# A change to a kernel

A Trainium2 kernel in Tile for eight cores. Each change is traced through the code before it is run; then its result is given, and at the end why.

## The inputs

From the reference program:

~~~python
kernel_name = 'mk_seq_postln_d1_jaxref_r4_5cb9ad'
_drawn_inputs = setup_float32
def setup_float32(seed: int=0):
    np.random.seed(seed)
    _w = jnp.asarray
    def _L0_attn_setup():
        import jax, jax.numpy as jnp
        import numpy as np
        B, S, E, H = (2, 512, 256, 16)
        D = E // H
        key = jax.random.key(0)
        ks = jax.random.split(key, 8)
        hidden_states = jax.random.normal(ks[0], (B, S, E), dtype=jnp.float32)
        Wq = jax.random.normal(ks[1], (E, E), dtype=jnp.float32) * 0.02
        Wk = jax.random.normal(ks[2], (E, E), dtype=jnp.float32) * 0.02
        Wv = jax.random.normal(ks[3], (E, E), dtype=jnp.float32) * 0.02
        bq = jnp.zeros((E,), jnp.float32)
        bk = jnp.zeros((E,), jnp.float32)
        bv = jnp.zeros((E,), jnp.float32)
        eye = jnp.eye(E, dtype=jnp.float32)
        Wfq = eye + jax.random.normal(ks[4], (E, E), dtype=jnp.float32) * 0.02
        Wfk = eye + jax.random.normal(ks[5], (E, E), dtype=jnp.float32) * 0.02
        bfq = jnp.zeros((E,), jnp.float32)
        bfk = jnp.zeros((E,), jnp.float32)
        return dict(hidden_states=hidden_states, Wq=Wq, bq=bq, Wk=Wk, bk=bk, Wv=Wv, bv=bv, Wfq=Wfq, bfq=bfq, Wfk=Wfk, bfk=bfk)
    _L0_attn_in = _L0_attn_setup()
    def _L0_ffn_setup():
        import jax, jax.numpy as jnp
        import numpy as np
        B, S, D, T = (4, 1024, 256, 8)
        key = jax.random.key(0)
        k1, k2, k3, k4 = jax.random.split(key, 4)
        x = jax.random.normal(k1, (B, S, D), dtype=jnp.float32)
        tile_sigs = jax.random.normal(k2, (T, D), dtype=jnp.float32)
        bound = 1.0 / np.sqrt(D)
        W = jax.random.uniform(k3, (T, D, D), minval=-bound, maxval=bound, dtype=jnp.float32)
        b = jax.random.uniform(k4, (T, D), minval=-bound, maxval=bound, dtype=jnp.float32)
        return {'x': x, 'tile_sigs': tile_sigs, 'W': W, 'b': b}
    _L0_ffn_in = _L0_ffn_setup()
    _d = {'L0_attn_hidden_states': _L0_attn_in['hidden_states'], 'L0_attn_Wq': _L0_attn_in['Wq'], 'L0_attn_bq': _L0_attn_in['bq'], 'L0_attn_Wk': _L0_attn_in['Wk'], 'L0_attn_bk': _L0_attn_in['bk'], 'L0_attn_Wv': _L0_attn_in['Wv'], 'L0_attn_bv': _L0_attn_in['bv'], 'L0_attn_Wfq': _L0_attn_in['Wfq'], 'L0_attn_bfq': _L0_attn_in['bfq'], 'L0_attn_Wfk': _L0_attn_in['Wfk'], 'L0_attn_bfk': _L0_attn_in['bfk'], 'L0_ffn_tile_sigs': _L0_ffn_in['tile_sigs'], 'L0_ffn_W': _L0_ffn_in['W'], 'L0_ffn_b': _L0_ffn_in['b']}
    _x0 = _d['L0_attn_hidden_states']
    _d['L0_attn_hidden_states'] = jax.random.normal(jax.random.fold_in(jax.random.key(0), 1), (4, 1024, 256), dtype=_x0.dtype)
    del _x0
    return _d
def setup_float32(seed=0):
    import zlib
    import numpy as np
    out = dict(_drawn_inputs(seed))
    spreads = {'L0_attn_bq': (0.0, 0.8),
     'L0_attn_bk': (0.0, 0.723),
     'L0_attn_bv': (0.0, 0.1),
     'L0_attn_bfq': (0.0, 0.414),
     'L0_attn_bfk': (0.0, 0.8)}
    factors = {'L0_attn_Wq': 3.13, 'L0_attn_Wfq': 3.15}
    for name, (base, spread) in spreads.items():
        noise = np.random.default_rng([zlib.crc32(name.encode()), seed]).standard_normal(out[name].shape)
        drawn = base * np.exp(spread * noise) if base else spread * noise
        out[name] = jnp.asarray(drawn.astype(out[name].dtype))
    for name, factor in factors.items():
        out[name] = (out[name] * factor).astype(out[name].dtype)
    return out
def setup_inputs():
    return {k: jnp.asarray(v).astype(jnp.bfloat16) for k, v in setup_float32(0).items()}
~~~

## The kernel

This version passes the check below.

~~~python
from contextlib import ExitStack
import concourse.bass as bass
from concourse import mybir
from concourse.libnrt import PhysicalAddress, logical_to_physical_core_id
from concourse.replica_groups import get_dma_mask_from_physical
ACT = mybir.ActivationFunctionType
ALU = mybir.AluOpType
AX = mybir.AxisListType
ET = mybir.EngineType
F32 = mybir.dt.float32
BF = mybir.dt.bfloat16
U32 = mybir.dt.uint32
EPS = 1e-5
PSUM = bass.MemoryType.PSUM
GROUPS = [list(range(8))]
def input_shard_spec():
    return {"L0_attn_hidden_states": (("core_a", "core_b"), "hbm", None)}
def kernel(tc, ins, outs):
    nc = tc.nc
    x_d = ins["L0_attn_hidden_states"]
    out_d = outs[0]
    pe, dve, act, pool = nc.tensor, nc.vector, nc.scalar, nc.gpsimd
    with (
        tc.tile_pool(name="const", bufs=1) as cp,
        tc.tile_pool(name="small", bufs=4) as sp,
        tc.tile_pool(name="xmp", bufs=4) as xp,
        tc.tile_pool(name="ps", bufs=8, space=PSUM) as ps,
        ExitStack() as es,
    ):
        def bank(shape, dt=F32):
            return ps.tile(shape, dt, name="b")
        wfk = cp.tile([128, 2, 256], BF, name="wfk")
        wk = cp.tile([128, 2, 256], BF, name="wk")
        x = cp.tile([128, 4, 256], BF, name="x")
        wv = cp.tile([128, 2, 256], BF, name="wv")
        wfq = cp.tile([128, 2, 256], BF, name="wfq")
        wq = cp.tile([128, 2, 256], BF, name="wq")
        wx = cp.tile([128, 8, 2, 256], BF, name="wx")
        bcol = cp.tile([128, 2, 2], BF, name="bcol")
        brow = cp.tile([128, 512], BF, name="brow")
        bvcol = cp.tile([128, 2], BF, name="bvcol")
        sig = cp.tile([8, 256], BF, name="sig")
        bx = cp.tile([128, 256], BF, name="bx")
        every = cp.tile([128, 4, 8, 256], BF, name="every")
        kvx = cp.tile([128, 2, 136], BF, name="kvx")
        ident = cp.tile([128, 128], BF, name="ident")
        ones = cp.tile([128, 512], BF, name="ones")
        dve.memset(ones[:], 1.0)
        dve.memset(brow[:], 0.0)
        dve.memset(bx[:], 0.0)
        rm = lambda n: ins[n][:, :].rearrange("(o p) m -> p o m", p=128)
        cm = lambda n: ins[n][:, :].rearrange("(p c) e -> p c e", c=2)
        xv = x_d[:, :, :].flatten().rearrange("(p j f) -> p j f", p=128, j=4)
        with tc.manual_schedule(engines={ET.Pool, ET.SP}):
            pool.memset(ident[:], 0.0)
            pool.affine_select(out=ident[:], in_=ident[:], compare_op=ALU.not_equal, fill=1.0, base=0, pattern=[[-1, 128]], channel_multiplier=1)
            nc.scalar.preload_act_table_set("natural_log_exp_and_others")
            nc.sync.dma_start(out=wfk[:], in_=rm("L0_attn_Wfk"))
            nc.scalar.dma_start(out=wk[:], in_=cm("L0_attn_Wk"))
            nc.sync.dma_start(out=x[:], in_=xv)
            nc.scalar.dma_start(out=wv[:], in_=rm("L0_attn_Wv"))
            nc.sync.dma_start(out=bcol[:, :, 0], in_=ins["L0_attn_bk"][:].rearrange("(p c) -> p c", c=2))
            nc.sync.dma_start(out=wfq[:], in_=rm("L0_attn_Wfq"))
            nc.sync.dma_start(out=wq[:], in_=cm("L0_attn_Wq"))
            pool.dma_start(out=brow[0:1, 0:256], in_=ins["L0_attn_bfk"][:].unsqueeze(0))
            pool.dma_start(out=bcol[:, :, 1], in_=ins["L0_attn_bq"][:].rearrange("(p c) -> p c", c=2))
            pool.dma_start(out=brow[0:1, 256:512], in_=ins["L0_attn_bfq"][:].unsqueeze(0))
            pool.dma_start(out=sig[:], in_=ins["L0_ffn_tile_sigs"][:, :])
            pool.dma_start(out=bvcol[:], in_=ins["L0_attn_bv"][:].rearrange("(c p) -> p c", p=128))
            pool.dma_start(out=bx[0:8, :], in_=ins["L0_ffn_b"][:, :])
            for h in range(4):
                nc.sync.dma_start(
                    out=wx[:, 2 * h : 2 * h + 2], in_=ins["L0_ffn_W"][2 * h : 2 * h + 2, :, :].rearrange("t (c p) e -> p t c e", p=128)
                )
        cc = es.enter_context(tc.collective(replica_groups=GROUPS, shared_outs=[kvx[:], every[:]], sems=5))
        bm = cp.tile([128, 136], BF, name="bm")
        pool.memset(bm[:], 1.0)
        bmv = bm[:, 0:128].rearrange("p (h d) -> p h d", d=16)
        bm8 = bm[:, 128:136]
        pool.affine_select(out=bm8, in_=bm8, compare_op=ALU.is_ge, fill=0.0, base=0, pattern=[[-16, 8]], channel_multiplier=1)
        pool.affine_select(out=bm8, in_=bm8, compare_op=ALU.is_ge, fill=0.0, base=15, pattern=[[16, 8]], channel_multiplier=-1)
        pool.affine_select(out=bmv, in_=bmv, compare_op=ALU.is_ge, fill=0.0, base=0, pattern=[[-16, 8], [0, 16]], channel_multiplier=1)
        pool.affine_select(out=bmv, in_=bmv, compare_op=ALU.is_ge, fill=0.0, base=15, pattern=[[16, 8], [0, 16]], channel_multiplier=-1)
        pidx = cp.tile([128, 1], F32, name="pidx")
        pool.iota(pidx[:], pattern=[[0, 1]], base=0, channel_multiplier=1, allow_small_or_imprecise_dtypes=True)
        inv128 = cp.tile([128, 128], BF, name="inv128")
        inv256 = cp.tile([128, 128], BF, name="inv256")
        epst = cp.tile([128, 1], F32, name="epst")
        cen0 = cp.tile([128, 128], BF, name="cen0")
        cen1 = cp.tile([128, 128], BF, name="cen1")
        xT = cp.tile([128, 2, 512], BF, name="xT")
        wfkT = cp.tile([128, 2, 256], BF, name="wfkT")
        wfqT = cp.tile([128, 2, 256], BF, name="wfqT")
        rhsk = cp.tile([128, 2, 512], BF, name="rhsk")
        rhsq = cp.tile([128, 2, 256], BF, name="rhsq")
        biask = cp.tile([128, 256], BF, name="biask")
        bvc = cp.tile([128, 2], BF, name="bvc")
        biasq = cp.tile([128, 256], BF, name="biasq")
        ek = cp.tile([128, 4, 256], BF, name="ek")
        va = cp.tile([128, 4, 2, 129], BF, name="va")
        kvo = cp.tile([128, 2, 136], BF, name="kvo")
        eq = cp.tile([128, 4, 256], BF, name="eq")
        qT = cp.tile([128, 2, 512], BF, name="qT")
        sgn = cp.tile([8, 256], BF, name="sgn")
        sgnT = cp.tile([128, 2, 8], BF, name="sgnT")
        sgnc = cp.tile([128, 2, 8], BF, name="sgnc")
        attn = cp.tile([128, 4, 256], BF, name="attn")
        attnT = cp.tile([128, 2, 512], BF, name="attnT")
        xcT = cp.tile([128, 2, 512], BF, name="xcT")
        sq = cp.tile([128, 2, 512], BF, name="sq")
        idxB = cp.tile([128, 512], BF, name="idxB")
        stdB = cp.tile([128, 512], F32, name="stdB")
        oh = cp.tile([128, 512], BF, name="oh")
        z = cp.tile([128, 4, 256], BF, name="z")
        HS = [slice(0, 256), slice(256, 512)]
        cen = [cen0, cen1]
        def js(j):
            return slice(j * 128, (j + 1) * 128)
        def filler(n, cols=512):
            for _ in range(n):
                pe.matmul(junk[:, 0:cols], ones[:, 0:128], ones[:, 0:cols], start=True, stop=True)
        def wT(src, strided, split):
            p = [bank([128, 256], BF) for _ in range(2)] if split else bank([128, 2, 256], BF)
            for c in range(2):
                for o in range(2):
                    blk = src[:, o, bass.DynSlice(c, 128, 2)] if strided else src[:, o, js(c)]
                    pe.transpose(p[c][:, js(o)] if split else p[:, c, js(o)], blk, ident[:])
            return p
        def product(w, wfT, split):
            p = [bank([128, 256]) for _ in range(2)] if split else bank([128, 2, 256])
            for i in range(2):
                for c in range(2):
                    pe.matmul(p[i][:] if split else p[:, i, :], w[:, c, js(i)], wfT[:, c, :], start=c == 0, stop=c == 1)
            return p
        def bias_mm(row, col, wfT):
            p = bank([128, 256])
            pe.matmul(p[:], ones[:, 0:128], row, start=True, stop=False)
            for c in range(2):
                pe.matmul(p[:], bcol[:, c, col : col + 1].to_broadcast([128, 128]), wfT[:, c, :], start=False, stop=c == 1)
            return p
        pk, nmk, zk, rz = [None] * 4, [None] * 4, [None] * 4, [None] * 4
        pv_ = [None] * 2
        def k_mm(j):
            pk[j] = bank([128, 256])
            for c in range(2):
                pe.matmul(pk[j][:], xT[:, c, js(j)], rhsk[:, c, 0:256], start=c == 0, stop=False)
            pe.matmul(pk[j][:], inv128[:], biask[:], start=False, stop=True)
        def v_mm(h):
            pv_[h] = bank([128, 2, 256])
            for jj in range(2):
                for c in range(2):
                    pe.matmul(pv_[h][:, jj, :], xT[:, c, js(2 * h + jj)], rhsk[:, c, 256:512], start=c == 0, stop=c == 1)
        def k_max(j):
            nmk[j] = sp.tile([128, 1], F32, name="nm")
            dve.tensor_reduce(nmk[j][:], pk[j][:], AX.X, ALU.max, negate=True)
        def k_exp(j):
            zk[j] = sp.tile([128, 1], F32, name="zk")
            act.activation(ek[:, j, :], pk[j][:], ACT.Exp, bias=nmk[j][:], accum_out=zk[j][:])
        def k_rz(j):
            rz[j] = sp.tile([128, 1], F32, name="rz")
            dve.reciprocal(rz[j][:], zk[j][:])
            pool.tensor_copy(va[:, j, :, 128], rz[j][:].to_broadcast([128, 2]))
        def v_scale(j, eng):
            src = pv_[j // 2][:, j % 2].rearrange("p (g d) -> p g d", g=2)
            if eng == "v":
                dve.tensor_scalar(va[:, j, :, 0:128], src, rz[j][:], None, ALU.mult)
            else:
                act.activation(va[:, j, :, 0:128], src, ACT.Copy, scale=rz[j][:])
        def kv_mm(kv, j):
            for g in range(2):
                pe.matmul(kv[:, g, 0:129], ek[:, j, js(g)], va[:, j, g, :], start=j == 0 and g == 0, stop=j == 3 and g == 1)
        pq, nmq = [None] * 4, [None] * 4
        def q_mm(j):
            pq[j] = bank([128, 256])
            for c in range(2):
                pe.matmul(pq[j][:], xT[:, c, js(j)], rhsq[:, c, :], start=c == 0, stop=False)
            pe.matmul(pq[j][:], inv128[:], biasq[:], start=False, stop=True)
        def q_max(j):
            nmq[j] = sp.tile([128, 1], F32, name="nm")
            dve.tensor_reduce(nmq[j][:], pq[j][:], AX.X, ALU.max, negate=True)
        def q_exp(j):
            act.activation(eq[:, j, :], pq[j][:], ACT.Exp, bias=nmq[j][:])
        def q_T(h):
            p = bank([128, 2, 256], BF)
            for jj in range(2):
                for g in range(2):
                    pe.transpose(p[:, g, js(jj)], eq[:, 2 * h + jj, js(g)], ident[:])
            return p
        def q_evac(h, p):
            dve.tensor_copy(qT[:, :, HS[h]], p[:])
        cx, xc, sc = [None] * 4, [None] * 2, [None] * 2
        def ctx(j, src):
            if src is kvo:
                cx[j] = bank([128, 2, 136])
            for g in range(2):
                pe.matmul(cx[j][:, g, :], qT[:, g, js(j)], src[:, g, :], start=src is kvo and g == 0, stop=src is kvx and g == 1)
        def xc_x(h):
            xc[h] = bank([128, 2, 256])
            for c in range(2):
                for i in range(2):
                    pe.matmul(xc[h][:, c, :], cen[c ^ i][:], xT[:, i, HS[h]], start=i == 0 and c == 0, stop=False)
                pe.matmul(xc[h][:, c, :], ident[:], bvc[:, c : c + 1].to_broadcast([128, 256]), start=False, stop=False)
        def scores_x(h):
            sc[h] = bank([128, 2, 10])
            for jj in range(2):
                for c in range(2):
                    pe.matmul(sc[h][:, jj, 0:8], xT[:, c, js(2 * h + jj)], sgnc[:, c, :], start=c == 0 and jj == 0, stop=False)
                    pe.matmul(sc[h][:, jj, 0:8], bvcol[:, c : c + 1].to_broadcast([128, 128]), sgnc[:, c, :], start=False, stop=False)
        def attn_out(h):
            rd = sp.tile([128, 2, 2, 8], F32, name="rd")
            for jj in range(2):
                dve.reciprocal(rd[:, jj], cx[2 * h + jj][:, :, 128:136])
            for jj in range(2):
                dve.tensor_tensor(
                    attn[:, 2 * h + jj, :].rearrange("p (g h d) -> p g h d", g=2, d=16),
                    cx[2 * h + jj][:, :, 0:128].rearrange("p g (h d) -> p g h d", d=16),
                    rd[:, jj].unsqueeze(3).to_broadcast([128, 2, 8, 16]),
                    ALU.mult,
                )
        def attn_T(h):
            p = bank([128, 2, 256], BF)
            for jj in range(2):
                for c in range(2):
                    pe.transpose(p[:, c, js(jj)], attn[:, 2 * h + jj, js(c)], ident[:])
            act.copy(attnT[:, :, HS[h]], p[:])
        def scores_attn(h):
            for jj in range(2):
                for c in range(2):
                    pe.matmul(sc[h][:, jj, 0:8], attnT[:, c, js(2 * h + jj)], sgnc[:, c, :], start=False, stop=c == 1 and jj == 1)
        def xc_attn(h):
            for c in range(2):
                for i in range(2):
                    pe.matmul(xc[h][:, c, :], cen[c ^ i][:], attnT[:, i, HS[h]], start=False, stop=i == 1 and c == 1)
        def xc_out(h):
            act.copy(xcT[:, :, HS[h]], xc[h][:])
        def route(h):
            mi = sp.tile([128, 2, 8], U32, name="mi")
            mx = sp.tile([128, 2, 8], F32, name="mx")
            for jj in range(2):
                dve.max(mx[:, jj], sc[h][:, jj, 0:8])
            for jj in range(2):
                dve.max_index(mi[:, jj, :], mx[:, jj], sc[h][:, jj, 0:8])
            di = sp.tile([128, 2, 128], BF, name="di")
            dve.tensor_tensor(di[:], ident[:].unsqueeze(1).to_broadcast([128, 2, 128]), mi[:, :, 0:1].to_broadcast([128, 2, 128]), ALU.mult)
            return di
        def route_out(h, di):
            pi = bank([128, 256])
            pe.matmul(pi[:], ones[:, 0:128], di[:], start=True, stop=True)
            act.copy(idxB[:, HS[h]], pi[:])
        def std(h):
            act.activation(sq[:, :, HS[h]], xc[h][:], ACT.Square)
            pv = bank([128, 256])
            for c in range(2):
                pe.matmul(pv[:], inv256[:], sq[:, c, HS[h]], start=c == 0, stop=c == 1)
            for jj in range(2):
                for c in range(2):
                    pe.matmul(sc[h][:, jj, 8:9], sq[:, c, js(2 * h + jj)], inv256[:, 0:1], start=c == 0, stop=c == 1)
            return pv
        def std_out(h, pv):
            lv = sp.tile([128, 256], F32, name="lvB")
            act.activation(lv[:], pv[:], ACT.Ln, bias=epst[:])
            act.activation(stdB[:, HS[h]], lv[:], ACT.Exp, scale=0.5)
        def onehot(h):
            dve.scalar_tensor_tensor(oh[:, HS[h]], idxB[:, HS[h]], pidx[:], stdB[:, HS[h]], ALU.is_equal, ALU.mult)
            e2 = sp.tile([128, 2], F32, name="e2")
            dve.tensor_scalar(e2[:], sc[h][:, :, 8], EPS, EPS, ALU.add, ALU.mult)
            return e2
        mks = {}
        def mask(h, t):
            if t < 8:
                mks[h, t] = xp.tile([128, 256], BF, name="mk")
                dve.tensor_scalar(mks[h, t][:], idxB[:, HS[h]], float(t), None, ALU.is_equal)
        def masked(h, t):
            xm = xp.tile([128, 2, 256], BF, name="xm")
            dve.tensor_tensor(xm[:], xcT[:, :, HS[h]], mks[h, t][:].unsqueeze(1).to_broadcast([128, 2, 256]), ALU.mult)
            return xm
        def ffn_begin(h):
            pz = [bank([128, 256]) for _ in range(2)]
            for jj in range(2):
                for c in range(2):
                    pe.matmul(pz[jj][:, js(c)], xcT[:, c, js(2 * h + jj)], ident[:], start=c == 0, stop=False)
            return pz
        def ffn_expert(pz, t, xm):
            for jj in range(2):
                for c in range(2):
                    pe.matmul(pz[jj][:], xm[:, c, js(jj)], wx[:, t, c, :], start=False, stop=False)
        def ffn_end(h, pz):
            for jj in range(2):
                pe.matmul(pz[jj][:], oh[:, js(2 * h + jj)], bx[:], start=False, stop=True)
        def ln2(h, pz, e2, eng):
            mv = sp.tile([128, 2, 2], F32, name="mv2")
            rs = sp.tile([128, 2], F32, name="rs2")
            st = sp.tile([128, 2, 6], F32, name="st2")
            for jj in range(2):
                dve.bn_stats(st[:, jj], pz[jj][:])
            for jj in range(2):
                dve.bn_aggr(mv[:, jj], st[:, jj])
            lv = sp.tile([128, 2], F32, name="lv")
            for jj in range(2):
                act.activation(lv[:, jj : jj + 1], mv[:, jj, 1:2], ACT.Ln, bias=e2[:, jj : jj + 1])
            act.activation(rs[:], lv[:], ACT.Exp, scale=-0.5)
            nmr = sp.tile([128, 2], F32, name="nmr")
            if eng == "v":
                dve.scalar_tensor_tensor(nmr[:, 0:1], mv[:, 0, 0:1], -1.0, rs[:, 0:1], ALU.mult, ALU.mult)
                act.activation(z[:, 2 * h], pz[0][:], ACT.Identity, scale=rs[:, 0:1], bias=nmr[:, 0:1])
                dve.tensor_scalar(z[:, 2 * h + 1], pz[1][:], mv[:, 1, 0:1], rs[:, 1:2], ALU.subtract, ALU.mult)
            else:
                dve.scalar_tensor_tensor(nmr[:], mv[:, :, 0], -1.0, rs[:], ALU.mult, ALU.mult)
                for jj in range(2):
                    act.activation(z[:, 2 * h + jj], pz[jj][:], ACT.Identity, scale=rs[:, jj : jj + 1], bias=nmr[:, jj : jj + 1])
        out_v = out_d[:, :, :].flatten().rearrange("(r p j f) -> j p r f", r=8, p=128, j=4)
        def emit(j):
            inc = cc.remote_dma_broadcast_einops(every[:, j], z[:, j, :], remote_sem=cc.sems[j], repeat="R p f -> S p R f")
            cc.wait_inc(cc.sems[j], inc, acquire=[every[:, j]])
            nc.sync.dma_start(out=out_v[j], in_=every[:, j])
        with tc.manual_schedule(engines={ET.PE, ET.DVE, ET.Activation}):
            dve.memset(inv128[:], 1.0 / 128)
            dve.memset(inv256[:], 1.0 / 256)
            dve.memset(cen1[:], -1.0 / 256)
            dve.memset(epst[:], EPS)
            dve.tensor_tensor(cen0[:], ident[:], cen1[:], ALU.add)
            junk = bank([128, 512])
            filler(4)
            p = wT(wfk, True, True)
            dve.tensor_copy(wfkT[:, 0], p[0][:])
            act.copy(wfkT[:, 1], p[1][:])
            filler(1)
            p = product(wk, wfkT, True)
            dve.tensor_copy(rhsk[:, 0, 0:256], p[0][:])
            act.copy(rhsk[:, 1, 0:256], p[1][:])
            pt = bank([128, 2, 512], BF)
            for j in range(4):
                for c in range(2):
                    pe.transpose(pt[:, c, js(j)], x[:, j, js(c)], ident[:])
            dve.tensor_copy(xT[:, :, 0:256], pt[:, :, 0:256])
            pb = bias_mm(brow[:, 0:256], 0, wfkT)
            p = wT(wv, False, False)
            act.copy(biask[:], pb[:])
            dve.tensor_copy(xT[:, :, 256:512], pt[:, :, 256:512])
            act.copy(rhsk[:, :, 256:512], p[:])
            k_mm(0)
            k_mm(1)
            p = wT(wfq, True, False)
            k_max(0)
            dve.tensor_copy(wfqT[:], p[:])
            k_exp(0)
            k_mm(2)
            k_mm(3)
            k_max(1)
            k_exp(1)
            v_mm(0)
            k_max(2)
            v_mm(1)
            pqw = product(wq, wfqT, False)
            k_exp(2)
            k_rz(0)
            pqb = bias_mm(brow[:, 256:512], 1, wfqT)
            k_max(3)
            k_exp(3)
            k_rz(1)
            v_scale(1, "v")
            v_scale(0, "s")
            kv = bank([128, 2, 136])
            kv_mm(kv, 0)
            kv_mm(kv, 1)
            act.copy(rhsq[:], pqw[:])
            k_rz(2)
            v_scale(2, "v")
            act.copy(biasq[:], pqb[:])
            k_rz(3)
            v_scale(3, "v")
            kv_mm(kv, 2)
            kv_mm(kv, 3)
            q_mm(0)
            q_mm(1)
            dve.tensor_tensor(kvo[:, :, 0:128], kv[:, :, 0:128], bm[:, 0:128].unsqueeze(1).to_broadcast([128, 2, 128]), ALU.mult)
            dve.tensor_tensor(kvo[:, :, 128:136], bm[:, 128:136].unsqueeze(1).to_broadcast([128, 2, 8]), kv[:, :, 128:129].to_broadcast([128, 2, 8]), ALU.mult)
            s_kv = cc.sems[4]
            for arm in tc.SwitchCoreId([ET.Pool], n=128):
                me = arm.logical % 8
                peer = logical_to_physical_core_id(arm.logical - me + (me ^ 1), arm.node_id_4)
                pa = PhysicalAddress.from_phys(peer, node_id=arm.node_id_4)
                mask_ = get_dma_mask_from_physical(arm.pa.phys, peer)
                cc.remote_dma(kvx[:], kvo[:], remote_sem=s_kv, pid=pa.pnc, routing_id=pa.rid, dma_engine_mask=mask_)
            cc.wait_inc(s_kv, 16, acquire=[kvx[:]])
            act.sign(sgn[:], sig[:])
            q_max(0)
            q_exp(0)
            q_max(1)
            q_exp(1)
            q_mm(2)
            q_mm(3)
            q_max(2)
            q_exp(2)
            pg = bank([128, 2, 8], BF)
            for c in range(2):
                pe.transpose(pg[:, c, :], sgn[:, js(c)], ident[0:8, 0:8])
            dve.tensor_copy(sgnT[:], pg[:])
            pt0 = q_T(0)
            q_evac(0, pt0)
            q_max(3)
            q_exp(3)
            pg = bank([128, 2, 9])
            for c in range(2):
                for i in range(2):
                    pe.matmul(pg[:, c, 0:8], cen[c ^ i][:], sgnT[:, i, :], start=i == 0, stop=i == 1)
                for i in range(2):
                    pe.matmul(pg[:, c, 8:9], cen[c ^ i][:], bvcol[:, i : i + 1], start=i == 0, stop=i == 1)
            dve.tensor_copy(sgnc[:], pg[:, :, 0:8])
            dve.tensor_copy(bvc[:], pg[:, :, 8])
            ctx(0, kvo)
            ctx(1, kvo)
            ctx(0, kvx)
            ctx(1, kvx)
            attn_out(0)
            scores_x(0)
            xc_x(0)
            pt1 = q_T(1)
            q_evac(1, pt1)
            attn_T(0)
            scores_attn(0)
            xc_attn(0)
            di0 = route(0)
            xc_out(0)
            for j in (2, 3):
                ctx(j, kvo)
                ctx(j, kvx)
            route_out(0, di0)
            attn_out(1)
            xc_x(1)
            scores_x(1)
            attn_T(1)
            scores_attn(1)
            xc_attn(1)
            pz0 = ffn_begin(0)
            mask(0, 0)
            mask(0, 1)
            for t in range(8):
                xm = masked(0, t)
                mask(0, t + 2)
                ffn_expert(pz0, t, xm)
                if t == 0:
                    pv0 = std(0)
                    std_out(0, pv0)
                    di1 = route(1)
                if t == 1:
                    xc_out(1)
                    route_out(1, di1)
                if t == 3:
                    pv1 = std(1)
                    std_out(1, pv1)
                    e20 = onehot(0)
            ffn_end(0, pz0)
            pz1 = ffn_begin(1)
            mask(1, 0)
            mask(1, 1)
            for t in range(8):
                xm = masked(1, t)
                mask(1, t + 2)
                ffn_expert(pz1, t, xm)
                if t == 1:
                    ln2(0, pz0, e20, "s")
                if t == 4:
                    e21 = onehot(1)
            ffn_end(1, pz1)
            ln2(1, pz1, e21, "v")
            for j in range(4):
                emit(j)
~~~

## The check

Each version is built for the chip and then run in the instruction-level simulator with its race detector on. The run must end, and the outputs must be finite and agree with the reference within bounds. A version can fail by a data race, a semaphore race, a deadlock, NaN or inf, wrong values, a read of memory that it has not written, or a refusal by the build. The simulator fills memory that was never written with NaN and refuses most reads of bytes that still belong to an earlier tile. Tile gives a tile its slot at its first write; tiles of one tag take their slots in the order in which the code first writes them, while other ready work may be reordered; a deadlock over slots is found when the kernel is built.

## Change 1, to the kernel above

~~~diff
--- before.py
+++ after.py
@@ -41,7 +41,7 @@
         bvcol = cp.tile([128, 2], BF, name="bvcol")
         sig = cp.tile([8, 256], BF, name="sig")
         bx = cp.tile([128, 256], BF, name="bx")
-        every = cp.tile([128, 4, 8, 256], BF, name="every")
+        every = cp.tile([128, 8, 4, 256], BF, name="every")
         kvx = cp.tile([128, 2, 136], BF, name="kvx")
         ident = cp.tile([128, 128], BF, name="ident")
         ones = cp.tile([128, 512], BF, name="ones")
@@ -56,10 +56,11 @@
             pool.affine_select(out=ident[:], in_=ident[:], compare_op=ALU.not_equal, fill=1.0, base=0, pattern=[[-1, 128]], channel_multiplier=1)
             nc.scalar.preload_act_table_set("natural_log_exp_and_others")
             nc.sync.dma_start(out=wfk[:], in_=rm("L0_attn_Wfk"))
-            nc.scalar.dma_start(out=wk[:], in_=cm("L0_attn_Wk"))
-            nc.sync.dma_start(out=x[:], in_=xv)
-            nc.scalar.dma_start(out=wv[:], in_=rm("L0_attn_Wv"))
-            nc.sync.dma_start(out=bcol[:, :, 0], in_=ins["L0_attn_bk"][:].rearrange("(p c) -> p c", c=2))
+            nc.scalar.dma_start(out=x[:, 0:2], in_=xv[:, 0:2])
+            nc.sync.dma_start(out=wk[:], in_=cm("L0_attn_Wk"))
+            nc.scalar.dma_start(out=bcol[:, :, 0], in_=ins["L0_attn_bk"][:].rearrange("(p c) -> p c", c=2))
+            nc.sync.dma_start(out=wv[:], in_=rm("L0_attn_Wv"))
+            nc.scalar.dma_start(out=x[:, 2:4], in_=xv[:, 2:4])
             nc.sync.dma_start(out=wfq[:], in_=rm("L0_attn_Wfq"))
             nc.sync.dma_start(out=wq[:], in_=cm("L0_attn_Wq"))
             pool.dma_start(out=brow[0:1, 0:256], in_=ins["L0_attn_bfk"][:].unsqueeze(0))
@@ -81,8 +82,10 @@
         pool.affine_select(out=bm8, in_=bm8, compare_op=ALU.is_ge, fill=0.0, base=15, pattern=[[16, 8]], channel_multiplier=-1)
         pool.affine_select(out=bmv, in_=bmv, compare_op=ALU.is_ge, fill=0.0, base=0, pattern=[[-16, 8], [0, 16]], channel_multiplier=1)
         pool.affine_select(out=bmv, in_=bmv, compare_op=ALU.is_ge, fill=0.0, base=15, pattern=[[16, 8], [0, 16]], channel_multiplier=-1)
-        pidx = cp.tile([128, 1], F32, name="pidx")
-        pool.iota(pidx[:], pattern=[[0, 1]], base=0, channel_multiplier=1, allow_small_or_imprecise_dtypes=True)
+        iota8 = cp.tile([128, 8], F32, name="iota8")
+        pool.iota(iota8[:], pattern=[[1, 8]], base=0, channel_multiplier=0, allow_small_or_imprecise_dtypes=True)
+        ohp = cp.tile([128, 4, 128], BF, name="ohp")
+        pool.memset(ohp[:], 0.0)
         inv128 = cp.tile([128, 128], BF, name="inv128")
         inv256 = cp.tile([128, 128], BF, name="inv256")
         epst = cp.tile([128, 1], F32, name="epst")
@@ -109,7 +112,6 @@
         xcT = cp.tile([128, 2, 512], BF, name="xcT")
         sq = cp.tile([128, 2, 512], BF, name="sq")
         idxB = cp.tile([128, 512], BF, name="idxB")
-        stdB = cp.tile([128, 512], F32, name="stdB")
         oh = cp.tile([128, 512], BF, name="oh")
         z = cp.tile([128, 4, 256], BF, name="z")
         HS = [slice(0, 256), slice(256, 512)]
@@ -140,6 +142,13 @@
             return p
         pk, nmk, zk, rz = [None] * 4, [None] * 4, [None] * 4, [None] * 4
         pv_ = [None] * 2
+        def k_mm_direct(j):
+            pk[j] = bank([128, 256])
+            pe.matmul(pk[j][:], ones[:, 0:128], brow[:, 0:256], start=True, stop=False)
+            for c in range(2):
+                pe.matmul(pk[j][:], bcol[:, c, 0:1].to_broadcast([128, 128]), wfkT[:, c, :], start=False, stop=False)
+            for c in range(2):
+                pe.matmul(pk[j][:], xT[:, c, js(j)], rhsk[:, c, 0:256], start=False, stop=c == 1)
         def k_mm(j):
             pk[j] = bank([128, 256])
             for c in range(2):
@@ -199,7 +208,6 @@
             for c in range(2):
                 for i in range(2):
                     pe.matmul(xc[h][:, c, :], cen[c ^ i][:], xT[:, i, HS[h]], start=i == 0 and c == 0, stop=False)
-                pe.matmul(xc[h][:, c, :], ident[:], bvc[:, c : c + 1].to_broadcast([128, 256]), start=False, stop=False)
         def scores_x(h):
             sc[h] = bank([128, 2, 10])
             for jj in range(2):
@@ -229,12 +237,14 @@
                     pe.matmul(sc[h][:, jj, 0:8], attnT[:, c, js(2 * h + jj)], sgnc[:, c, :], start=False, stop=c == 1 and jj == 1)
         def xc_attn(h):
             for c in range(2):
+                pe.matmul(xc[h][:, c, :], ident[:], bvc[:, c : c + 1].to_broadcast([128, 256]), start=False, stop=False)
                 for i in range(2):
                     pe.matmul(xc[h][:, c, :], cen[c ^ i][:], attnT[:, i, HS[h]], start=False, stop=i == 1 and c == 1)
         def xc_out(h):
             act.copy(xcT[:, :, HS[h]], xc[h][:])
+        mis, stds, e2s, oh8s = [None] * 2, [None] * 2, [None] * 2, [None] * 2
         def route(h):
-            mi = sp.tile([128, 2, 8], U32, name="mi")
+            mi = mis[h] = sp.tile([128, 2, 8], U32, name="mi")
             mx = sp.tile([128, 2, 8], F32, name="mx")
             for jj in range(2):
                 dve.max(mx[:, jj], sc[h][:, jj, 0:8])
@@ -249,70 +259,66 @@
             act.copy(idxB[:, HS[h]], pi[:])
         def std(h):
             act.activation(sq[:, :, HS[h]], xc[h][:], ACT.Square)
-            pv = bank([128, 256])
-            for c in range(2):
-                pe.matmul(pv[:], inv256[:], sq[:, c, HS[h]], start=c == 0, stop=c == 1)
             for jj in range(2):
                 for c in range(2):
                     pe.matmul(sc[h][:, jj, 8:9], sq[:, c, js(2 * h + jj)], inv256[:, 0:1], start=c == 0, stop=c == 1)
-            return pv
-        def std_out(h, pv):
-            lv = sp.tile([128, 256], F32, name="lvB")
-            act.activation(lv[:], pv[:], ACT.Ln, bias=epst[:])
-            act.activation(stdB[:, HS[h]], lv[:], ACT.Exp, scale=0.5)
+        def std_out(h):
+            lv = sp.tile([128, 2], F32, name="lvB")
+            act.activation(lv[:], sc[h][:, :, 8], ACT.Ln, bias=epst[:])
+            stds[h] = sp.tile([128, 2], F32, name="std")
+            act.activation(stds[h][:], lv[:], ACT.Exp, scale=0.5)
+        def onehot_eq(h):
+            oh8s[h] = sp.tile([128, 2, 8], F32, name="oh8")
+            dve.tensor_tensor(oh8s[h][:], iota8[:].unsqueeze(1).to_broadcast([128, 2, 8]), mis[h][:, :, 0:1].to_broadcast([128, 2, 8]), ALU.is_equal)
         def onehot(h):
-            dve.scalar_tensor_tensor(oh[:, HS[h]], idxB[:, HS[h]], pidx[:], stdB[:, HS[h]], ALU.is_equal, ALU.mult)
-            e2 = sp.tile([128, 2], F32, name="e2")
-            dve.tensor_scalar(e2[:], sc[h][:, :, 8], EPS, EPS, ALU.add, ALU.mult)
-            return e2
+            e2s[h] = sp.tile([128, 2], F32, name="e2")
+            dve.tensor_scalar(e2s[h][:], sc[h][:, :, 8], EPS, EPS, ALU.add, ALU.mult)
+            dve.tensor_tensor(ohp[:, 2 * h : 2 * h + 2, 0:8], oh8s[h][:], stds[h][:].unsqueeze(2).to_broadcast([128, 2, 8]), ALU.mult)
+            p = bank([128, 2, 128], BF)
+            for jj in range(2):
+                pe.transpose(p[:, jj, :], ohp[:, 2 * h + jj, :], ident[:])
+            act.copy(oh[:, HS[h]], p[:])
         mks = {}
         def mask(h, t):
             if t < 8:
-                mks[h, t] = xp.tile([128, 256], BF, name="mk")
+                mks[h, t] = xp.tile([128, 256], BF, name=f"mk{h}", bufs=4 + 4 * h)
                 dve.tensor_scalar(mks[h, t][:], idxB[:, HS[h]], float(t), None, ALU.is_equal)
         def masked(h, t):
             xm = xp.tile([128, 2, 256], BF, name="xm")
             dve.tensor_tensor(xm[:], xcT[:, :, HS[h]], mks[h, t][:].unsqueeze(1).to_broadcast([128, 2, 256]), ALU.mult)
             return xm
-        def ffn_begin(h):
-            pz = [bank([128, 256]) for _ in range(2)]
-            for jj in range(2):
-                for c in range(2):
-                    pe.matmul(pz[jj][:, js(c)], xcT[:, c, js(2 * h + jj)], ident[:], start=c == 0, stop=False)
-            return pz
-        def ffn_expert(pz, t, xm):
-            for jj in range(2):
-                for c in range(2):
-                    pe.matmul(pz[jj][:], xm[:, c, js(jj)], wx[:, t, c, :], start=False, stop=False)
-        def ffn_end(h, pz):
-            for jj in range(2):
-                pe.matmul(pz[jj][:], oh[:, js(2 * h + jj)], bx[:], start=False, stop=True)
-        def ln2(h, pz, e2, eng):
-            mv = sp.tile([128, 2, 2], F32, name="mv2")
-            rs = sp.tile([128, 2], F32, name="rs2")
-            st = sp.tile([128, 2, 6], F32, name="st2")
-            for jj in range(2):
-                dve.bn_stats(st[:, jj], pz[jj][:])
-            for jj in range(2):
-                dve.bn_aggr(mv[:, jj], st[:, jj])
-            lv = sp.tile([128, 2], F32, name="lv")
-            for jj in range(2):
-                act.activation(lv[:, jj : jj + 1], mv[:, jj, 1:2], ACT.Ln, bias=e2[:, jj : jj + 1])
-            act.activation(rs[:], lv[:], ACT.Exp, scale=-0.5)
-            nmr = sp.tile([128, 2], F32, name="nmr")
+        def masked1(j, t):
+            xm = xp.tile([128, 2, 128], BF, name="xm1")
+            dve.tensor_tensor(xm[:], xcT[:, :, js(j)], mks[j // 2, t][:, js(j % 2)].unsqueeze(1).to_broadcast([128, 2, 128]), ALU.mult)
+            return xm
+        pz = [None] * 4
+        def ffn_begin(j):
+            pz[j] = bank([128, 256])
+            for c in range(2):
+                pe.matmul(pz[j][:, js(c)], xcT[:, c, js(j)], ident[:], start=c == 0, stop=False)
+        def ffn_expert(j, t, xm, o):
+            for c in range(2):
+                pe.matmul(pz[j][:], xm[:, c, js(o)], wx[:, t, c, :], start=False, stop=False)
+        def ffn_end(j):
+            pe.matmul(pz[j][:], oh[:, js(j)], bx[:], start=False, stop=True)
+        mvs, rss = [None] * 4, [None] * 4
+        def ln2_stats(j):
+            st = sp.tile([128, 6], F32, name="st2")
+            dve.bn_stats(st[:], pz[j][:])
+            mvs[j] = sp.tile([128, 2], F32, name="mv2")
+            dve.bn_aggr(mvs[j][:], st[:])
+            lv = sp.tile([128, 1], F32, name="lv")
+            act.activation(lv[:], mvs[j][:, 1:2], ACT.Ln, bias=e2s[j // 2][:, j % 2 : j % 2 + 1])
+            rss[j] = sp.tile([128, 1], F32, name="rs2")
+            act.activation(rss[j][:], lv[:], ACT.Exp, scale=-0.5)
+        def ln2_out(j, eng):
             if eng == "v":
-                dve.scalar_tensor_tensor(nmr[:, 0:1], mv[:, 0, 0:1], -1.0, rs[:, 0:1], ALU.mult, ALU.mult)
-                act.activation(z[:, 2 * h], pz[0][:], ACT.Identity, scale=rs[:, 0:1], bias=nmr[:, 0:1])
-                dve.tensor_scalar(z[:, 2 * h + 1], pz[1][:], mv[:, 1, 0:1], rs[:, 1:2], ALU.subtract, ALU.mult)
+                dve.tensor_scalar(z[:, j], pz[j][:], mvs[j][:, 0:1], rss[j][:], ALU.subtract, ALU.mult)
             else:
-                dve.scalar_tensor_tensor(nmr[:], mv[:, :, 0], -1.0, rs[:], ALU.mult, ALU.mult)
-                for jj in range(2):
-                    act.activation(z[:, 2 * h + jj], pz[jj][:], ACT.Identity, scale=rs[:, jj : jj + 1], bias=nmr[:, jj : jj + 1])
-        out_v = out_d[:, :, :].flatten().rearrange("(r p j f) -> j p r f", r=8, p=128, j=4)
-        def emit(j):
-            inc = cc.remote_dma_broadcast_einops(every[:, j], z[:, j, :], remote_sem=cc.sems[j], repeat="R p f -> S p R f")
-            cc.wait_inc(cc.sems[j], inc, acquire=[every[:, j]])
-            nc.sync.dma_start(out=out_v[j], in_=every[:, j])
+                nmr = sp.tile([128, 1], F32, name="nmr")
+                dve.scalar_tensor_tensor(nmr[:], mvs[j][:, 0:1], -1.0, rss[j][:], ALU.mult, ALU.mult)
+                act.activation(z[:, j], pz[j][:], ACT.Identity, scale=rss[j][:], bias=nmr[:])
+        out_v = out_d[:, :, :].flatten().rearrange("(r p j f) -> p r j f", r=8, p=128, j=4)
         with tc.manual_schedule(engines={ET.PE, ET.DVE, ET.Activation}):
             dve.memset(inv128[:], 1.0 / 128)
             dve.memset(inv256[:], 1.0 / 256)
@@ -324,30 +330,34 @@
             p = wT(wfk, True, True)
             dve.tensor_copy(wfkT[:, 0], p[0][:])
             act.copy(wfkT[:, 1], p[1][:])
-            filler(1)
+            pt = bank([128, 2, 256], BF)
+            for j in range(2):
+                for c in range(2):
+                    pe.transpose(pt[:, c, js(j)], x[:, j, js(c)], ident[:])
+            dve.tensor_copy(xT[:, :, 0:256], pt[:])
             p = product(wk, wfkT, True)
             dve.tensor_copy(rhsk[:, 0, 0:256], p[0][:])
             act.copy(rhsk[:, 1, 0:256], p[1][:])
-            pt = bank([128, 2, 512], BF)
-            for j in range(4):
-                for c in range(2):
-                    pe.transpose(pt[:, c, js(j)], x[:, j, js(c)], ident[:])
-            dve.tensor_copy(xT[:, :, 0:256], pt[:, :, 0:256])
+            pvt = wT(wv, False, False)
+            k_mm_direct(0)
+            pt = bank([128, 2, 256], BF)
+            for j in range(2):
+                for c in range(2):
+                    pe.transpose(pt[:, c, js(j)], x[:, 2 + j, js(c)], ident[:])
             pb = bias_mm(brow[:, 0:256], 0, wfkT)
-            p = wT(wv, False, False)
+            act.copy(rhsk[:, :, 256:512], pvt[:])
+            k_max(0)
             act.copy(biask[:], pb[:])
-            dve.tensor_copy(xT[:, :, 256:512], pt[:, :, 256:512])
-            act.copy(rhsk[:, :, 256:512], p[:])
-            k_mm(0)
+            dve.tensor_copy(xT[:, :, 256:512], pt[:])
             k_mm(1)
-            p = wT(wfq, True, False)
-            k_max(0)
-            dve.tensor_copy(wfqT[:], p[:])
             k_exp(0)
             k_mm(2)
+            k_max(1)
+            act.sign(sgn[:], sig[:])
+            p = wT(wfq, True, False)
             k_mm(3)
-            k_max(1)
             k_exp(1)
+            dve.tensor_copy(wfqT[:], p[:])
             v_mm(0)
             k_max(2)
             v_mm(1)
@@ -356,21 +366,33 @@
             k_rz(0)
             pqb = bias_mm(brow[:, 256:512], 1, wfqT)
             k_max(3)
+            pg = bank([128, 2, 8], BF)
+            for c in range(2):
+                pe.transpose(pg[:, c, :], sgn[:, js(c)], ident[0:8, 0:8])
             k_exp(3)
             k_rz(1)
             v_scale(1, "v")
             v_scale(0, "s")
+            dve.tensor_copy(sgnT[:], pg[:])
+            act.copy(rhsq[:], pqw[:])
             kv = bank([128, 2, 136])
             kv_mm(kv, 0)
             kv_mm(kv, 1)
-            act.copy(rhsq[:], pqw[:])
             k_rz(2)
             v_scale(2, "v")
             act.copy(biasq[:], pqb[:])
             k_rz(3)
             v_scale(3, "v")
             kv_mm(kv, 2)
+            pg = bank([128, 2, 9])
+            for c in range(2):
+                for i in range(2):
+                    pe.matmul(pg[:, c, 0:8], cen[c ^ i][:], sgnT[:, i, :], start=i == 0, stop=i == 1)
+                for i in range(2):
+                    pe.matmul(pg[:, c, 8:9], cen[c ^ i][:], bvcol[:, i : i + 1], start=i == 0, stop=i == 1)
             kv_mm(kv, 3)
+            dve.tensor_copy(sgnc[:], pg[:, :, 0:8])
+            dve.tensor_copy(bvc[:], pg[:, :, 8])
             q_mm(0)
             q_mm(1)
             dve.tensor_tensor(kvo[:, :, 0:128], kv[:, :, 0:128], bm[:, 0:128].unsqueeze(1).to_broadcast([128, 2, 128]), ALU.mult)
@@ -383,7 +405,6 @@
                 mask_ = get_dma_mask_from_physical(arm.pa.phys, peer)
                 cc.remote_dma(kvx[:], kvo[:], remote_sem=s_kv, pid=pa.pnc, routing_id=pa.rid, dma_engine_mask=mask_)
             cc.wait_inc(s_kv, 16, acquire=[kvx[:]])
-            act.sign(sgn[:], sig[:])
             q_max(0)
             q_exp(0)
             q_max(1)
@@ -392,31 +413,20 @@
             q_mm(3)
             q_max(2)
             q_exp(2)
-            pg = bank([128, 2, 8], BF)
-            for c in range(2):
-                pe.transpose(pg[:, c, :], sgn[:, js(c)], ident[0:8, 0:8])
-            dve.tensor_copy(sgnT[:], pg[:])
+            q_max(3)
+            xc_x(0)
             pt0 = q_T(0)
             q_evac(0, pt0)
-            q_max(3)
             q_exp(3)
-            pg = bank([128, 2, 9])
-            for c in range(2):
-                for i in range(2):
-                    pe.matmul(pg[:, c, 0:8], cen[c ^ i][:], sgnT[:, i, :], start=i == 0, stop=i == 1)
-                for i in range(2):
-                    pe.matmul(pg[:, c, 8:9], cen[c ^ i][:], bvcol[:, i : i + 1], start=i == 0, stop=i == 1)
-            dve.tensor_copy(sgnc[:], pg[:, :, 0:8])
-            dve.tensor_copy(bvc[:], pg[:, :, 8])
+            scores_x(0)
             ctx(0, kvo)
             ctx(1, kvo)
             ctx(0, kvx)
             ctx(1, kvx)
             attn_out(0)
-            scores_x(0)
-            xc_x(0)
             pt1 = q_T(1)
             q_evac(1, pt1)
+            xc_x(1)
             attn_T(0)
             scores_attn(0)
             xc_attn(0)
@@ -425,44 +435,78 @@
             for j in (2, 3):
                 ctx(j, kvo)
                 ctx(j, kvx)
+            scores_x(1)
             route_out(0, di0)
             attn_out(1)
-            xc_x(1)
-            scores_x(1)
             attn_T(1)
             scores_attn(1)
             xc_attn(1)
-            pz0 = ffn_begin(0)
+            ffn_begin(0)
+            ffn_begin(1)
             mask(0, 0)
             mask(0, 1)
             for t in range(8):
                 xm = masked(0, t)
                 mask(0, t + 2)
-                ffn_expert(pz0, t, xm)
+                for j in range(2):
+                    ffn_expert(j, t, xm, j)
                 if t == 0:
-                    pv0 = std(0)
-                    std_out(0, pv0)
+                    std(0)
+                if t == 2:
                     di1 = route(1)
-                if t == 1:
                     xc_out(1)
+                    std_out(0)
+                    onehot_eq(0)
+                if t == 3:
                     route_out(1, di1)
-                if t == 3:
-                    pv1 = std(1)
-                    std_out(1, pv1)
-                    e20 = onehot(0)
-            ffn_end(0, pz0)
-            pz1 = ffn_begin(1)
+                    std(1)
+                    onehot_eq(1)
+                if t == 5:
+                    onehot(0)
+                    std_out(1)
+            ffn_end(0)
+            ffn_end(1)
+            ffn_begin(2)
             mask(1, 0)
             mask(1, 1)
             for t in range(8):
-                xm = masked(1, t)
+                xm = masked1(2, t)
                 mask(1, t + 2)
-                ffn_expert(pz1, t, xm)
-                if t == 1:
-                    ln2(0, pz0, e20, "s")
+                ffn_expert(2, t, xm, 0)
+                if t == 2:
+                    ln2_stats(0)
+                if t == 3:
+                    ln2_stats(1)
+                    onehot(1)
+                if t == 5:
+                    ln2_out(0, "s")
+                if t == 6:
+                    ln2_out(1, "s")
+            ffn_end(2)
+            ffn_begin(3)
+            for t in range(8):
+                xm = masked1(3, t)
+                ffn_expert(3, t, xm, 0)
                 if t == 4:
-                    e21 = onehot(1)
-            ffn_end(1, pz1)
-            ln2(1, pz1, e21, "v")
-            for j in range(4):
-                emit(j)
+                    ln2_stats(2)
+                if t == 7:
+                    ln2_out(2, "s")
+            ffn_end(3)
+            ln2_stats(3)
+            ln2_out(3, "v")
+            pieces = [(0, 2), (2, 3), (3, 4)]
+            for arm in tc.SwitchCoreId([ET.Pool, ET.SP], n=128):
+                me = arm.logical % 8
+                base = arm.logical - me
+                phys = [logical_to_physical_core_id(base + r, arm.node_id_4) for r in range(8)]
+                if me:
+                    pa = PhysicalAddress.from_phys(phys[0], node_id=arm.node_id_4)
+                    mask_ = get_dma_mask_from_physical(phys[me], phys[0])
+                    for i, (lo, hi) in enumerate(pieces):
+                        cc.remote_dma(every[:, me, lo:hi], z[:, lo:hi], remote_sem=cc.sems[i], pid=pa.pnc, routing_id=pa.rid, dma_engine_mask=mask_)
+                else:
+                    inc = sum(bin(get_dma_mask_from_physical(phys[r], phys[0])).count("1") for r in range(1, 8))
+                    for i, (lo, hi) in enumerate(pieces):
+                        cc.wait_inc(cc.sems[i], inc, acquire=[every[:, 1:8, lo:hi]])
+                        nc.sync.dma_start(out=out_v[:, 0:1, lo:hi], in_=z[:, lo:hi].unsqueeze(1))
+                        nc.sync.dma_start(out=out_v[:, 1:8, lo:hi], in_=every[:, 1:8, lo:hi])
~~~

### Trace

1. Hunks in order.
 - `every` becomes `[128, 8, 4, 256]` (16 KiB per partition, as before).
 - Loads: `x` is split into halves; `x` and `bcol[:, :, 0]` go to the scalar queue, `wk` and `wv` to sync.
 - `pidx` is replaced by `iota8` and a zeroed `ohp`; `stdB` goes.
 - `k_mm_direct` is added; the `bvc` matmul moves from `xc_x` to `xc_attn`.
 - `std`/`std_out`/`onehot` work per token on `[128, 2]`, with `mis, stds, e2s, oh8s`; `onehot` transposes `ohp` through a bank.
 - Tags: `mk0` (4 bufs), `mk1` (8), `xm1` (4); `pz`, `mv2`, `rs2`, `st2` become per `j`.
 - Schedule: K start, sign chain, `xc_x`, `scores_x` and the two FFN loops are reordered.
 - Output: broadcast plus full output on each core becomes remote DMAs to core 0, which alone writes `out_d`.

2. Loads. `xv[:, 0:2]` and `xv[:, 2:4]` together cover all four `j`. `wk` keeps `cm`, `wv` keeps `rm`. The scalar and sync queues have no common completion order, but each destination is a distinct tile or slice whose readers Tile makes wait. `brow` still has its DVE memset ahead of the row DMAs, so rows 1 to 127 are zero.

3. Is the direct K product equal to `k_mm`? It opens with `ones` times `brow[:, 0:256]`, `start=True`, then two bias matmuls and two data matmuls with `start=False`, the last stopping. The old path averaged the identical rows of `biask` by 1/128. Same sum without one bf16 rounding. `wfkT`, `rhsk[:, c, 0:256]` and `xT[:, :, 0:256]` are written above it; `biask` is copied before `k_mm(1)`.

4. Second `x` transpose: `pt` is a fresh `[128, 2, 256]`, filled from `x[:, 2 + j]` at `js(0)` and `js(1)`, copied into `xT[:, :, 256:512]`. The first user of those columns is `k_mm(2)`, later in the code. `pvt` has its own name, so rebinding `p` does not lose it.

5. Sign chain. `sgn` is written before its transposes; the first `pg` is copied to `sgnT` before `pg` is rebound. `sgnc` and `bvc` are copied before `scores_x(0)` and `xc_attn(0)`. The second `pg` sits between `kv_mm(kv, 2)` and `kv_mm(kv, 3)`: does its `start=True` clear kv's bits? A first matmul clears only its own 2 KiB bank (the Trainium skill, PSUM page), and these are two live tiles, each padded to a bank.

6. `xc` group. `xc_x` opens with `start` only at c=0, i=0; c=1 finds clear bits and overwrites, i=1 adds. The moved `bvc` matmul has `start=False` onto set bits, so it adds. Nothing else writes that bank in between.

7. `sc` bank. `scores_x` starts once, `scores_attn` adds. `std` writes column 8 with `start=c == 0`, clearing bits of the finished scores but not data. `route(1)` at t=2 precedes `std(1)` at t=3, so no scores are still accumulating. `std_out(0)` at t=2 reads column 8 written at t=0; `std_out(1)` at t=5 reads that of t=3. The value is the mean square over 256 features, with tokens on partitions.

8. Bank count, 8 slots, in code order. Early: `pvt`, `pk0`, `pt`, `pb` = 4. Middle: `pk3`, two V banks, `pqw`, `pqb`, `pg` = 6. Attention: `xc0, sc0, xc1, cx2, cx3, sc1`, then `pi` = 7. After `attn_out(1)` come `xc0, sc0, xc1, sc1, pz0, pz1` = 6; Square at t=0 ends `xc0`, and `pi` at t=3 again gives 6. Last loops: at most `sc1`, four `pz` and the transpose bank. No ninth live tile, so this closes in numbers.

9. Mask slots. `mk0`: at t, at most masks t, t+1, t+2 live, 3 of 4. `mk1`: masks 0 to 7 are read by `masked1(2, t)` and again by `masked1(3, t)`; eight live, eight slots. `xm1` is 16 short-lived tiles in 4 slots. `mv2`, `rs2`, `lv` have four each over four `j`.

10. One-hot. `iota8` holds 0..7 in each partition; comparing with `mis[h][:, :, 0:1]` mixes F32 and U32, as `route` already mixes BF and U32 in `tensor_tensor`. `ohp[..., 0:8]` gets the product, columns 8 to 127 are zero by memset, and the transpose places expert on partitions, matching `bx` rows 0 to 7. Order: `onehot(0)` at t=5 follows `std_out(0)` and `onehot_eq(0)`; `onehot(1)` in the `j=2` loop follows `std_out(1)`. `ffn_end` and `ln2_stats` come after their `onehot`.

11. Shape question: `act.copy(oh[:, HS[h]], p[:])` has out `[128, 256]` and in `[128, 2, 128]`. Both cover 256 elements per partition in the same order, so the values are right. Whether the builder demands equal rank for this instruction is not in the printed lines; `pe.matmul(pi[:], ..., di[:])` mixes ranks the same way, on another engine. This stays a residual risk.

12. FFN. `ffn_begin(j)` starts at c=0 and overwrites the other half at c=1. For h=0, `xm[:, c, js(j)]` picks the token block; for j=3, mask `js(1)` and `xcT` `js(3)` agree. Order for j=2 holds: `xc_out(1)` ran at t=2 of the first loop, `route_out(1)` at t=3.

13. Output. Core `me` sends `z[:, lo:hi]` to `every[:, me, lo:hi]` on core 0: equal shapes, disjoint blocks. Three pieces use sems 0, 1, 2; the KV exchange uses 4. Can a wait be met early? Each semaphore gets one DMA from each of seven senders, and `inc` is the sum of all seven mask popcounts. The KV wait uses a constant 16 for one masked DMA, which agrees if each engine in a 16-bit mask posts one. The mask widths are not printed. No subset of senders reaches the full sum under that counting.

14. `every[:, 0]` is never written, but core 0 reads only `1:8` and stores its own `z` directly. `out_v` is `p r j f`, matching both sources. Cores 1 to 7 leave `out_d` unwritten; whether the comparison uses only core 0's copy is not shown.

15. No fault follows from the traced lines. The riskiest new access is core 0's read of `every[:, 1:8, lo:hi]`, closed by `cc.wait_inc(cc.sems[i], inc, acquire=...)` with its own semaphore per piece. Residual doubts are the rank mismatch in the copy and outputs written on one core only. The forecast is a pass.

Verdict before the run: it passes the check (chance of passing: 73 in 100).

### Result

The version passed the check.

## Why change 1 passed

A near version deadlocked:

~~~text
concourse.bass_interp.DeadlockException: Deadlock detected!
Tile mk_753 (needed by I-754, InstTensorScalarPtr from kernel.py::285) is waiting for a slot of tag 'mk' (without tag= or offset=, a tile's tag is its name) of pool 'xmp' (bufs=4); all of that tag's slots are held by mk_735, mk_737, mk_741, mk_747.
If the tiles on a line above must be live at the same time, raise bufs= for their tag or give some of them another tag.
Core 0, ins I-758, InstBNStats from kernel.py::307 deadlocked waiting for instruction I-754, InstTensorScalarPtr from kernel.py::285 to start in instruction I-758
[cut]
~~~

From that version to this one:

~~~diff
--- before.py
+++ after.py
@@ -282,5 +282,5 @@
         def mask(h, t):
             if t < 8:
-                mks[h, t] = xp.tile([128, 256], BF, name="mk")
+                mks[h, t] = xp.tile([128, 256], BF, name=f"mk{h}", bufs=4 + 4 * h)
                 dve.tensor_scalar(mks[h, t][:], idxB[:, HS[h]], float(t), None, ALU.is_equal)
         def masked(h, t):
~~~

The weakest spot is the second half's masks. `masked1(2, t)` and, after `ffn_begin(3)`, `masked1(3, t)` both read `mks[1, t]`, so none of the eight masks can be released before the second loop. `name=f"mk{h}", bufs=4 + 4 * h` gives tag `mk1` eight slots for eight tiles, and `mk0` four where at most three are live.

The near version differs only in that line: one tag `mk`, four slots. `mask(1, 0)`, `mask(1, 1)`, then the calls at t=0 and t=1 fill them. The message's holders mk_735, mk_737, mk_741, mk_747 fit these four, and mk_753 is likely `mask(1, 4)` at t=2. The waiting `InstBNStats` I-758 fits `ln2_stats(0)`, the next DVE work at t=2. The first release needs `masked1(3, 0)`, later in DVE's manual order, so the wait closes on itself.

The kernel before the change also had four `mk` slots. There each mask had one reader, `masked(h, t)`, issued before `mask(h, t + 2)`, so three sufficed.

The rule, that a tag's simultaneously live tiles must fit its `bufs`, comes from the message. The near version gives no program; this one on a chip is not run.

The trace in hindsight. The forecast was right. Step 9 decided it: "eight live, eight slots", which recounts correctly, and at most three of four for `mk0`.

Step 8 overcounts in "at most `sc1`, four `pz` and the transpose bank". `ln2_out(0, "s")` and `ln2_out(1, "s")` precede `ffn_begin(3)`, and `onehot(1)` reads `sc1` for the last time before it first writes its transpose bank. In code order the peak there is four: `pz[0]`, `pz[1]`, `pz[2]`, and either `sc1` or the transpose bank. The conclusion stands.

The pass settles step 10's mixed F32 and U32 operands, step 11's rank mismatch and step 14's outputs written by core 0 alone, for this check. Step 13's mask widths rested on unprinted code; the run's end shows the counts agree.

To carry over. When a change makes a second loop reread tiles that a first loop produced, count every tile live from its write to its last reader in the second loop and compare that with the tag's `bufs`, including tiles of other phases that share the tag.
